# A change to a kernel

A Trainium2 kernel in raw Bass. Each change is traced through the code before it is run; then its result is given, and at the end why.

## The inputs

The reference program's inputs, by name, type and shape:

~~~text
x: float32 [8, 1024, 512]
cond_1024: float32 [8, 512]
L0_cond_Wqkv: float32 [512, 1536]
L0_cond_bqkv: float32 [1536]
L0_cond_Wproj: float32 [512, 512]
L0_cond_bproj: float32 [512]
L0_cond_W1: float32 [512, 2048]
L0_cond_b1: float32 [2048]
L0_cond_W2: float32 [2048, 512]
L0_cond_b2: float32 [512]
L0_cond_Wt: float32 [512, 3072]
L0_cond_bt: float32 [3072]
L0_cond_g1: float32 [512]
L0_cond_be1: float32 [512]
L0_cond_g2: float32 [512]
L0_cond_be2: float32 [512]
L1_cond_w_proj: float32 [1024, 512]
L1_cond_b_proj: float32 [1024]
L1_cond_rms_weight: float32 [512]
~~~

## The kernel

This version passes the check below. Parts that the changes do not touch are left out, as marked.

~~~python
import numpy as np
from contextlib import ExitStack
import concourse.bass as bass
from concourse import mybir
def build_block(nc, t, out):
    fp32 = mybir.dt.float32
    fp32r = mybir.dt.float32r
    ALU = mybir.AluOpType
    ACT = mybir.ActivationFunctionType
    AX = mybir.AxisListType
    class Lane:
        def __init__(self, done):
            self.done, self.count, self.todo, self.waited = done, 0, [], {}
        def put(self, make, after=(), signal=True):
            self.hold(after)
            if signal:
                self.count += 1
                self.todo.append(lambda e: make(e).then_inc(self.done, 1))
            else:
                self.todo.append(make)
            return (self.done, self.count)
        def hold(self, after):
            for sem, value in after:
                if self.waited.get(sem.name, 0) < value:
                    self.waited[sem.name] = value
                    self.todo.append(lambda e, s=sem, v=value: e.wait_ge(s, v))
        def move(self, dst, src, arrival, after=()):
            self.hold(after)
            arrival.value += 16
            dst, src = (v.bitcast(fp32) if v.dtype == fp32r else v for v in (dst, src))
            self.todo.append(lambda e: e.dma_start(dst, src).then_inc(arrival.sem, 16))
            return (arrival.sem, arrival.value)
        def run(self, engine):
            for make in self.todo:
                make(engine)
    class Arrival:
        def __init__(self, sem):
            self.sem, self.value = sem, 0
    class Ring:
        def __init__(self, buffers):
            self.buffers, self.free, self.turn = buffers, [[] for _ in buffers], 0
        def take(self):
            i = self.turn % len(self.buffers)
            self.turn += 1
            return i, self.buffers[i], self.free[i]
    B, L, D = t["x"].shape
    P = 128
    H, HD = 16, 32
    MLP = t["W1"].shape[1]
    KD = D // P
    KM = MLP // P
    CH = 512
    NCH = L // CH
    TT = CH // P
    NG = H * HD // P
    GH = P // HD
    KT = L // P
    LN_EPS, RMS_EPS, Q_EPS = 1e-5, 1e-6, 1e-5
    SCALE = float(HD) ** -0.5
    ROUND = 12582912.0
    whole = ExitStack()
    with whole:
        def sem(name):
            return whole.enter_context(nc.semaphore(name))
        ALIGN = 32
        holes = [[(nc.sbuf_base + ALIGN - 1) // ALIGN * ALIGN, nc.sbuf_top // ALIGN * ALIGN]]
        def place(name, shape, dt=fp32, top=False):
            size = -(-int(np.prod(shape[1:])) * 4 // ALIGN) * ALIGN
            fits = [x for x in holes if x[1] - x[0] >= size]
            assert fits, f"no room for {name}: {size} bytes, holes {holes}"
            if top:
                fits[-1][1] -= size
                at = fits[-1][1]
            else:
                at = fits[0][0]
                fits[0][0] += size
            return nc.alloc_sbuf_tensor_at(name, shape, dt, offset=at), (at, at + size)
        def give_back(ranges):
            cuts = sorted([list(x) for x in ranges] + [x for x in holes if x[0] < x[1]])
            holes[:] = []
            for lo, hi in cuts:
                if holes and holes[-1][1] == lo:
                    holes[-1][1] = hi
                else:
                    holes.append([lo, hi])
        class Region:
            def __init__(self, top=False):
                self.ranges, self.top = [], top
            def __call__(self, name, shape, dt=fp32):
                view, span = place(name, shape, dt, self.top)
                self.ranges.append(span)
                return view
            def close(self):
                give_back(self.ranges)
                self.ranges = []
# ... lines 96 to 100 left out
        def arrival(name):
            arrivals.append(Arrival(sem(name)))
            return arrivals[-1]
        def everything():
            return ([(l.done, l.count) for l in lanes if l.count]
                    + [(a.sem, a.value) for a in arrivals if a.value])
        qk_dram = nc.dram_tensor("qk_parts", (B, 2, 2 * D, L), fp32, kind="Internal").ap()
        v_dram = nc.dram_tensor("v_rows", (B, L, D), fp32, kind="Internal").ap()
        x1_dram = nc.dram_tensor("x_after_attention", (B, L, D), fp32, kind="Internal").ap()
        rows_dram = nc.dram_tensor("cond_rows", (6, B, D), fp32, kind="Internal").ap()
        GATE1, GATE1_BIAS, GATE2, GATE2_BIAS, RMS_SCALE, RMS_SHIFT = range(6)
        psum = whole.enter_context(nc.psum_tensor("psum", [P, 8, 512], fp32))
# ... lines 113 to 122 left out
        t_ones = pool.put(lambda e: e.memset(ones[:, :], 1.0))
        def three_pass(dst, terms, after, between=None):
            parts = []
            for lh, ll, rh, rl in terms:
# ... lines 127 to 135 left out
            return token
        def split_weights(raw, hi, lo, after, subtract=None):
            t_hi = act.put(lambda e: e.activation(hi, raw, ACT.Copy), after=after)
            t_lo = (subtract or dve).put(lambda e: e.tensor_tensor(lo, raw, hi.bitcast(fp32), ALU.subtract),
                           after=list(after) + [t_hi])
            return [t_hi, t_lo]
# ... lines 142 to 160 left out
        SIDE_BANK = 2
# ... lines 162 to 165 left out
        RAW = 3 * D // 2
# ... lines 167 to 185 left out
        for name, at, n in (("bt", 0, 24), ("g1", 24, 4), ("be1", 28, 4), ("g2", 32, 4),
                            ("be2", 36, 4), ("bqkv", 40, 8), ("b1", 48, KM)):
# ... lines 188 to 192 left out
        def load_wqkv(n):
            loads = []
            for k in range(KD):
                i_r, raw, free = wqkv_raw.take()
                loads.append(sp.move(raw[:, :], t["Wqkv"][k * P:(k + 1) * P,
                                                          n * RAW:(n + 1) * RAW],
                                     a_wraw[i_r], after=free))
            return loads
        def split_wqkv(n, loads):
            cut = slice(n * RAW, (n + 1) * RAW)
            for k in range(KD):
                t_s = split_weights(wqkv_raw.buffers[k][:, :], wqkv_hi[:, k, cut],
                                    wqkv_lo[:, k, cut], [loads[k]])
                wqkv_raw.free[k] = t_s
                t_wqkv[n] += t_s
# ... lines 208 to 216 left out
        mm_banks.free[0] = [t_siluT]
# ... lines 218 to 221 left out
        mm_banks.free[1] = [t_cols]
        def norm_vectors(half):
            bank = SIDE_BANK
            for j in range(2 * KD):
# ... lines 226 to 231 left out
            view = psum[:, bank, 0:2 * KD * B].rearrange("p (s k b) -> p s k b", s=2, k=KD)
            def col(at):
                return cols[:, at:at + KD].unsqueeze(2).to_broadcast([P, KD, B])
            bt_at = BT + half * 3 * KD
# ... lines 236 to 281 left out
        def next_side():
            while side_work and next(side_work[0], "end") == "end":
                side_work.pop(0)
        WR = t["w_proj"].shape[0] // P
        sq = sbq = Region()
        a_wp, a_cq, a_ob = arrival("a_wp"), arrival("a_cq"), arrival("a_out_bias")
        def quantise():
# ... lines 289 to 385 left out
            for n in range(2):
# ... lines 387 to 395 left out
                t_emb.append(t_e)
            t_e = dve.put(lambda e: e.scalar_tensor_tensor(
                emb[:, 0, :], emb[:, 0, :], 1.0, out_bias[:, 2, :], ALU.add, ALU.mult),
                after=[t_emb[0]])
            sp.move(rows_dram[4:6, :, :].rearrange("n b d -> b n d"), emb[:, :, :], a_rows,
                    after=[t_e, t_emb[1]])
            side_done.extend(everything())
            sq.close()
            yield
        side_work.append(quantise())
        def normalise(x_tile, xn_tile, st, mo, inv, t_in, after, eps=LN_EPS):
# ... lines 407 to 409 left out
            for i in range(TT):
                t_s2 = dve.put(lambda e, i=i: e.bn_aggr(mo[:, i, :], st[:, i, :]), after=[t_s])
            t_v = dve.put(lambda e: e.tensor_scalar(inv[:, :], mo[:, :, 1], eps, None, ALU.add),
                          after=[t_s2])
            t_v = dve.put(lambda e: e.reciprocal(inv[:, :], inv[:, :]), after=[t_v])
            t_q = act.put(lambda e: e.activation(inv[:, :], inv[:, :], ACT.Sqrt), after=[t_v])
            return [dve.put(lambda e, i=i: e.tensor_scalar(
                xn_tile[:, i, :], x_tile[:, i, :], mo[:, i, 0:1], inv[:, i:i + 1],
                ALU.subtract, ALU.mult), after=[t_q] + after) for i in range(TT)]
        PARTS = 3 * HD
        ROWS = PARTS + 2
        SMAX, ST, PV_BANK, DEN_BANK = (0, 1, 2), (3, 4, 5), 6, 7
        early = Region(top=True)
        wproj_region = Region(top=True)
        k_stack, q_stack, v_group = [], [], []
        t_ones_rows, t_wproj, prob_sum_read = [], [], []
        a_k = [arrival(f"a_k{i}") for i in range(2)]
        a_q = [arrival(f"a_q{i}") for i in range(3)]
        a_m = [arrival(f"a_m{i}") for i in range(3)]
        a_vg = [arrival(f"a_vg{i}") for i in range(2)]
        XR = 4
        a_xr = [arrival(f"a_xr{i}") for i in range(XR)]
        a_x1 = [arrival(f"a_x1{i}") for i in range(2)]
        a_g = [arrival(f"a_g{i}") for i in range(2)]
        a_wp2 = arrival("a_wproj")
        N_MAX = GH * TT * NCH
        MAXIMA = (14, 0, 9, 9)
        LEAD = MAXIMA[-1]
        def set_ones_rows(i):
            t_ones_rows.append(pool.put(lambda e: e.memset(
                k_stack[i][PARTS:ROWS, :, :].bitcast(fp32), 1.0)))
            pool.hold([t_ones_rows[i]])
        units = [(b, g, h) for b in range(B) for g in range(NG) for h in range(NCH)]
        NU = len(units)
        PER_B = NG * NCH
        k_free, q_free, vg_free = [[], []], [[], [], []], [[], []]
        t_k, t_q, t_vg, t_m, t_g = {}, {}, {}, {}, {}
        def load_group(G):
            b, g = divmod(G, NG)
            at = D + g * P
            for n, part in enumerate((0, 1, 0)):
                t_k[G] = sp.move(
                    k_stack[G % 2][n * HD:(n + 1) * HD, :, :],
                    qk_dram[b, part, at:at + P, :].rearrange("(h d) t -> d h t", h=GH),
                    a_k[G % 2], after=k_free[G % 2])
            t_vg[G] = sp.move(
                v_group[G % 2][:, :, :],
                v_dram[b, :, g * P:(g + 1) * P].rearrange("(k p) f -> p k f", p=P),
                a_vg[G % 2], after=vg_free[G % 2])
        def load_q(u):
            b, g, h = units[u]
            for n, part in enumerate((0, 0, 1)):
                t_q[u] = sp.move(
                    q_stack[u % 3][n * HD:(n + 1) * HD, :, :],
                    qk_dram[b, part, g * P:(g + 1) * P, h * CH:(h + 1) * CH]
                    .rearrange("(h d) t -> d h t", h=GH),
                    a_q[u % 3], after=q_free[u % 3])
        gates_read = [[], []]
        def load_gates(b):
            for n, kind in enumerate((GATE1, GATE1_BIAS)):
                t_g[b] = sp.move(gates[b % 2][:, n, :], rows_dram[kind, b].partition_broadcast(P),
                                 a_g[b % 2], after=gates_read[b % 2])
        smax_banks = Ring(list(SMAX))
        st_banks = Ring(list(ST))
        def smax_tile(u, n):
            b, g, _ = units[u]
            G = b * NG + g
            h, rest = divmod(n, TT * NCH)
            i, kh = divmod(rest, NCH)
            i_b, bank, free = smax_banks.take()
            q, k = q_stack[u % 3], k_stack[G % 2]
            t_mm = pe.put(lambda e: e.matmul(
                psum[:, bank, :], q[0:PARTS, h, i * P:(i + 1) * P],
                k[0:PARTS, h, kh * CH:(kh + 1) * CH], start=True, stop=True),
                after=free + [t_k[G], t_q[u]])
            t_r = dve.put(lambda e: e.reduce_max(max_part[:, n:n + 1], psum[:, bank, :], AX.X),
                          after=[t_mm] + max_part_read)
            smax_banks.free[i_b] = [t_r]
            return t_r
        max_part_read, max_q_read, negmax_read, to_send = [], [], [], []
        def gather_max(u, t_last):
            t_c = dve.put(lambda e: e.tensor_reduce(
                max_q[:, :], max_part[:, :].rearrange("p (n k) -> p n k", k=NCH), axis=AX.X,
                op=ALU.max), after=[t_last] + max_q_read)
            max_part_read[:] = [t_c]
            to_send.append((u, t_c))
        def send_max():
            u, t_c = to_send.pop()
            i_b, bank, free = smax_banks.take()
            t_tr = pe.put(lambda e: e.transpose(psum[0:GH * TT, bank, 0:P], max_q[:, :],
                                                ident[:, :]), after=free + [t_c])
            max_q_read[:] = [t_tr]
            t_hi = dve.put(lambda e: e.tensor_scalar(
                negmax_hi[:, :], psum[0:GH * TT, bank, 0:P], -1.0, None, ALU.mult),
                after=[t_tr] + negmax_read)
            t_lo = dve.put(lambda e: e.scalar_tensor_tensor(
                negmax_lo[:, :], psum[0:GH * TT, bank, 0:P], -1.0,
                negmax_hi[:, :].bitcast(fp32), ALU.mult, ALU.subtract), after=[t_hi])
            smax_banks.free[i_b] = [t_lo]
            for n, m in enumerate((negmax_hi, negmax_lo)):
                row = q_stack[u % 3][PARTS + n:PARTS + n + 1, :, :]
                t_m[u] = sp.move(row, m[:, :], a_m[u % 3],
                                 after=[t_hi, t_lo] + q_free[u % 3])
            negmax_read[:] = [t_m[u]]
        maxima_done = []
        def next_maximum():
            u, n = divmod(len(maxima_done), N_MAX)
            if u < NU:
                maxima_done.append(smax_tile(u, n))
                if n == N_MAX - 1:
                    gather_max(u, maxima_done[-1])
# ... lines 521 to 523 left out
        def load_x(c):
            if c < n_chunks:
                t_x[c] = sp.move(x_bufs[c % 2][:, :, :], x_chunk[c], a_x[c % 2],
                                 after=x_read[c % 2])
        def norm1(c):
            if c < n_chunks:
                t_xn[c] = normalise(x_bufs[c % 2], xn, stats, moments, inv_std, [t_x[c]], xn_read)
                x_read[c % 2] = t_xn[c]
                xn_read[:] = []
        def feature_block(c, f):
# ... lines 534 to 551 left out
            t_hi = act.put(lambda e: e.activation(hi[:, f, :], full[:, :], ACT.Copy),
                           after=[t_f] + hT.free[i_h])
            t_lo = dve.put(lambda e: e.tensor_tensor(
                lo[:, f, :], full[:, :], hi[:, f, :].bitcast(fp32), ALU.subtract),
                after=[t_hi] + hT.free[i_h])
            h_full.free[i_f] = [t_lo]
            t_h.setdefault(c, []).extend([t_hi, t_lo])
        norm1(0)
        split_wqkv(0, wqkv_loads)
# ... lines 561 to 568 left out
        for c in range(n_chunks):
            b, half = divmod(c, NCH)
            i_h = c % 2
            hi, lo = hT.buffers[i_h]
# ... lines 573 to 575 left out
            if c == n_chunks - 2:
                while side_work:
                    next_side()
                for lane in (act, dve, pool, sp):
                    lane.hold(side_done)
                k_stack.append(early("k_stack0", [ROWS, GH, L], fp32r))
                q_stack += [early(f"q_stack{i}", [ROWS, GH, CH], fp32r) for i in range(2)]
                v_group.append(early("v_group0", [P, KT, P]))
                max_part = early("max_part", [P, N_MAX])
                max_q = early("max_q", [P, GH * TT])
                negmax_hi = early("negmax_hi", [GH * TT, P], fp32r)
                negmax_lo = early("negmax_lo", [GH * TT, P], fp32r)
                prob_sum = early("prob_sum", [P, GH, CH])
                wproj_hi = wproj_region("wproj_hi", [P, KD, D], fp32r)
                wproj_lo = wproj_region("wproj_lo", [P, KD, D], fp32r)
                set_ones_rows(0)
                load_group(0)
                load_q(0)
                load_q(1)
                t_raw = sp.move(prob_sum[:, :, :],
                                t["Wproj"].rearrange("(k p) n -> p k n", p=P), a_wp2)
            if last_chunk:
                smax_banks.free[0], smax_banks.free[1] = tr_banks.free
                smax_banks.free[2] = bank_free[SIDE_BANK]
                t_wproj += split_weights(prob_sum[:, :, :], wproj_hi[:, :, :],
                                         wproj_lo[:, :, :], [t_raw])
                prob_sum_read[:] = t_wproj
            for j in range(2 * KD):
                i_mm, bank, free = mm_banks.take()
                t_mm = three_pass(psum[:, bank, :], [
                    (wqkv_hi[:, k, j * P:(j + 1) * P], wqkv_lo[:, k, j * P:(j + 1) * P],
                     hi[:, k, :], lo[:, k, :]) for k in range(KD)],
                    after=free + t_h[c] + t_wqkv[(j + 1) * P > RAW],
                    between=next_maximum if last_chunk else None)
                i_o, o, o_free = qk_out.take()
                bias = cols[:, BQK + j:BQK + j + 1]
                t_a = act.put(lambda e, o=o, bank=bank, bias=bias: e.activation(
                    o[:, 0, :], psum[:, bank, :], ACT.Identity, bias=bias),
                    after=[t_mm, t_cols] + o_free)
                t_b = dve.put(lambda e, o=o, bank=bank, bias=bias: e.scalar_tensor_tensor(
                    o[:, 1, :], psum[:, bank, :], bias, o[:, 0, :].bitcast(fp32),
                    ALU.add, ALU.subtract), after=[t_a] + o_free)
                mm_banks.free[i_mm] = [t_b]
                t_st = sp.move(qk_dram[b, :, j * P:(j + 1) * P, half * CH:(half + 1) * CH]
                               .rearrange("s p t -> p s t"), o[:, :, :], a_qk[i_o],
                               after=[t_a, t_b])
# ... lines 622 to 628 left out
            if last_chunk:
                send_max()
            for i in range(TT):
                i_mm, bank, free = mm_banks.take()
# ... lines 633 to 647 left out
        s1.close()
        for lane in (act, dve, pool, sp):
            lane.hold(s1_done)
        for i in range(len(ST)):
            st_banks.free[i] = mm_banks.free[i]
        s2 = sb = Region()
        k_stack.append(sb("k_stack1", [ROWS, GH, L], fp32r))
        set_ones_rows(1)
        q_stack.append(sb("q_stack2", [ROWS, GH, CH], fp32r))
        v_group.append(sb("v_group1", [P, KT, P]))
        probs = [sb(f"probs{i}", [P, GH, 2, CH]) for i in range(3)]
        project_region = Region(top=True)
        sb = project_region
        attn = [None, None]
        attn[(B - 1) % 2] = sb("attn_last", [P, NG, L])
        attn[B % 2] = s2("attn_other", [P, NG, L])
        attn_hi = [sb(f"attn_hi{i}", [P, NG, P], fp32r) for i in range(2)]
        attn_lo = [sb(f"attn_lo{i}", [P, NG, P], fp32r) for i in range(2)]
        x_res = [sb(f"x_res{i}", [P, D]) for i in range(XR)]
        x1_out = [sb(f"x1_out{i}", [P, D]) for i in range(2)]
        gates = [None, None]
        gates[(B - 1) % 2] = sb("gates_last", [P, 2, D])
        gates[B % 2] = s2("gates_other", [P, 2, D])
        den_inv = sb("den_inv", [P, CH])
        weighted = [sb(f"weighted{i}", [P, CH]) for i in range(2)]
        probs_read = [[], [], []]
        attn_hi_read = [[], []]
        attn_read = [[], []]
        attn_done = {}
        pv_free, den_free = list(mm_banks.free[3]), list(mm_banks.free[4])
        x1_read = [[], []]
        xr_read = [[] for _ in range(XR)]
        t_xr = {}
        def load_x_res(n):
            b, i = divmod(n, KT)
            t_xr[n] = sp.move(x_res[n % XR][:, :], t["x"][b, i * P:(i + 1) * P, :], a_xr[n % XR],
                              after=xr_read[n % XR])
        def project(n, ready=None):
            b, i = divmod(n, KT)
            src = attn[b % 2]
            cut = slice(i * P, (i + 1) * P)
            hi, lo = attn_hi[n % 2], attn_lo[n % 2]
            read = attn_hi_read[n % 2]
            t_hi = act.put(lambda e: e.activation(hi[:, :, :], src[:, :, cut], ACT.Copy),
                           after=(ready or attn_done[b]) + read)
            t_lo = dve.put(lambda e: e.tensor_tensor(
                lo[:, :, :], src[:, :, cut], hi[:, :, :].bitcast(fp32), ALU.subtract),
                after=[t_hi] + read)
            if i == KT - 1:
                attn_read[b % 2] = [t_hi, t_lo]
            t_xg = pool.put(lambda e: e.tensor_tensor(
                x_res[n % XR][:, :], x_res[n % XR][:, :], gates[b % 2][:, 1, :], ALU.add),
                after=[t_xr[n], t_g[b]])
            bank_of = []
            def first_half():
                i_b, bank, free = smax_banks.take()
                bank_of.extend((i_b, bank))
                products(range(KD // 2), free + [t_hi, t_lo] + t_wproj)
            def products(blocks, after):
                for k in blocks:
                    for a, w in ((hi, wproj_hi), (hi, wproj_lo), (lo, wproj_hi)):
                        last = k == KD - 1 and a is lo
                        t_mm = pe.put(lambda e, k=k, a=a, w=w, last=last: e.matmul(
                            psum[:, bank_of[1], :], a[:, k, :], w[:, k, :],
                            start=(k == 0 and a is hi and w is wproj_hi), stop=last),
                            after=after, signal=last)
                return t_mm
            def second_half():
                i_b, bank = bank_of
                t_mm = products(range(KD // 2, KD), ())
                attn_hi_read[n % 2] = [t_mm]
                o = x1_out[n % 2]
                t_y = dve.put(lambda e: e.tensor_tensor(
                    o[:, :], psum[:, bank, :], gates[b % 2][:, 0, :], ALU.mult),
                    after=[t_mm, t_g[b]] + x1_read[n % 2])
                smax_banks.free[i_b] = [t_y]
                t_x1 = dve.put(lambda e: e.tensor_tensor(
                    o[:, :], o[:, :], x_res[n % XR][:, :], ALU.add), after=[t_y, t_xg])
                xr_read[n % XR] = [t_x1]
                if i == KT - 1:
                    gates_read[b % 2] = [t_x1]
                x1_read[n % 2] = [sp.move(x1_dram[b, i * P:(i + 1) * P, :], o[:, :], a_x1[n % 2],
                                          after=[t_x1])]
            return first_half, second_half
        def slot(u, s):
            return (u * (KT // 2) + s) % len(probs)
        def value_products(u, s, j):
            b, g, _ = units[u]
            G = b * NG + g
            kt = 2 * s + j
            pb = probs[slot(u, s)]
            for h in range(GH):
                t_pv = pe.put(lambda e, h=h: e.matmul(
                    psum[h * HD:(h + 1) * HD, PV_BANK, :],
                    v_group[G % 2][:, kt, h * HD:(h + 1) * HD], pb[:, h, j, :],
                    start=(kt == 0), stop=(kt == KT - 1)),
                    after=(t_p[s] + [t_vg[G]] + pv_free) if h == 0 else (),
                    signal=(h == GH - 1))
            return t_pv
        load_gates(0)
        STEPS = KT // 2
        SUMMED = STEPS - 1
        LAST = KT // 2 - 1
        PROJ_LAG = PER_B + 1
        t_weighted, t_den = {}, {}
        weighted_read = [[], []]
        def sum_probs(u, s, t_p):
            pb = probs[slot(u, s)]
            if s == 0:
                t_sum = pool.put(lambda e: e.tensor_tensor(
                    prob_sum[:, :, :], pb[:, :, 0, :], pb[:, :, 1, :], ALU.add),
                    after=t_p + prob_sum_read)
            else:
                for j in range(2):
                    t_sum = pool.put(lambda e, j=j: e.tensor_tensor(
                        prob_sum[:, :, :], prob_sum[:, :, :], pb[:, :, j, :], ALU.add),
                        after=t_p + t_summed)
                    t_summed[:] = [t_sum]
            t_summed[:] = [t_sum]
        t_summed = []
        def denominators(u, n, last):
            term = prob_sum[:, :, :] if last else probs[slot(u, LAST)][:, :, n, :]
            for h in range(GH):
                t = pe.put(lambda e, h=h: e.matmul(
                    psum[h * HD:(h + 1) * HD, DEN_BANK, :], ones[:, :], term[:, h, :],
                    start=(n == 0), stop=last),
                    after=(t_summed if last else ()) or [t_ones] + den_free,
                    signal=(h == GH - 1))
            t_den[u] = t
            if last:
                prob_sum_read[:] = [t]
            else:
                probs_read[slot(u, LAST)] = probs_read[slot(u, LAST)] + [t]
        def normalise_attention(u):
            b, g, half = units[u]
            t_i = dve.put(lambda e: e.reciprocal(den_inv[:, :], psum[:, DEN_BANK, :]),
                          after=[t_den[u]])
            den_free[:] = [t_i]
            t_n = dve.put(lambda e: e.tensor_tensor(
                attn[b % 2][:, g, half * CH:(half + 1) * CH], weighted[u % 2][:, :],
                den_inv[:, :], ALU.mult), after=[t_i, t_weighted[u]] + attn_read[b % 2])
            weighted_read[u % 2] = [t_n]
            attn_done[b] = [t_n]
        for u, (b, g, half) in enumerate(units):
            G = b * NG + g
            if half == 0 and (G + 1) * NCH < NU:
                load_group(G + 1)
            if u + 2 < NU:
                load_q(u + 2)
            if u % PER_B == 1 and b >= 1:
                load_gates(b)
            tile = u - PROJ_LAG
            if tile >= 0:
                load_x_res(tile)
            t_p = {}
            for s in range(STEPS):
                pb = probs[slot(u, s)]
                t_p[s] = []
                def scores(h, s=s, pb=pb):
                    q, k = q_stack[u % 3], k_stack[G % 2]
                    for j in range(2):
                        kt = 2 * s + j
                        i_b, bank, free = st_banks.take()
                        t_mm = pe.put(lambda e, bank=bank, kt=kt: e.matmul(
                            psum[:, bank, :], k[0:ROWS, h, kt * P:(kt + 1) * P],
                            q[0:ROWS, h, :], start=True, stop=True),
                            after=free + [t_m[u], t_q[u], t_k[G], t_ones_rows[G % 2]])
                        t_e = act.put(lambda e, bank=bank, j=j: e.activation(
                            pb[:, h, j, :], psum[:, bank, :], ACT.Exp, scale=SCALE),
                            after=[t_mm] + probs_read[slot(u, s)])
                        st_banks.free[i_b] = [t_e]
                    t_p[s].append(t_e)
                    if s == LAST and h == GH - 1:
                        q_free[u % 3] = [t_mm]
                        if half == NCH - 1:
                            k_free[G % 2] = [t_mm]
                def values(s=s):
                    for j in range(2):
                        t_pv = value_products(u, s - 1, j)
                    probs_read[slot(u, s - 1)] = [t_pv] + t_summed
                def previous_denominators():
                    for n in range(3):
                        denominators(u - 1, n, n == 2)
                score = [lambda h=h: scores(h) for h in range(GH)]
                if s == 0:
                    middle = [previous_denominators] if u > 0 else []
                else:
                    middle = [values]
                last = []
                if s == 1:
                    if u > 0:
                        normalise_attention(u - 1)
                    if tile >= 0:
                        first_half, second_half = project(tile)
                        middle.append(first_half)
                        last.append(second_half)
                items = score[:2] + middle + score[2:] + last
                for n, item in enumerate(items):
                    item()
                    if to_send:
                        send_max()
                    for _ in range(MAXIMA[s] * n // len(items), MAXIMA[s] * (n + 1) // len(items)):
                        next_maximum()
                if s < SUMMED:
                    sum_probs(u, s, t_p[s])
            for j in range(2):
                t_pv = value_products(u, LAST, j)
            probs_read[slot(u, LAST)] = [t_pv]
            if half == NCH - 1:
                vg_free[G % 2] = [t_pv]
            t_weighted[u] = act.put(lambda e, u=u: e.activation(
                weighted[u % 2][:, :], psum[:, PV_BANK, :], ACT.Copy),
                after=[t_pv] + weighted_read[u % 2])
            pv_free[:] = [t_weighted[u]]
        tail = list(range(NU - PROJ_LAG, B * KT))
        assert tail[0] >= TT, "stage 3 starts with a chunk that the tail would write"
        before_last = attn_done[B - 1]
        for tile in tail[:XR]:
            load_x_res(tile)
        first_half, second_half = project(tail[0])
        denominators(NU - 1, 0, False)
        denominators(NU - 1, 1, False)
        first_half()
        second_half()
        load_x_res(tail[XR])
        denominators(NU - 1, 2, True)
        s2_done = everything()
        halves = project(tail[1], before_last)
        normalise_attention(NU - 1)
        for region in (s2, early):
            region.close()
        for lane in (act, dve, pool, sp):
            lane.hold(s2_done)
        s3 = sb = Region()
        HB = 2
        NPC = KM // HB
        w1_hi, w1_lo, w2_hi, w2_lo = [], [], [], []
        w_raw_region = Region(top=True)
        w_raw = Ring([w_raw_region(f"w_raw{i}", [P, HB * D]) for i in range(3)])
        a_wr = [arrival(f"a_wr{i}") for i in range(3)]
        t_w1, t_w2 = [], []
        def piece_buffers(count):
            for _ in range(count):
                n = len(w1_hi)
                for part, name in ((w1_hi, "w1_hi"), (w1_lo, "w1_lo")):
                    part.append(s3(f"{name}{n}", [P, KD, HB * P], fp32r))
                for part, name in ((w2_hi, "w2_hi"), (w2_lo, "w2_lo")):
                    part.append(s3(f"{name}{n}", [P, HB, D], fp32r))
        def load_weights(m):
            n, which = divmod(m, 2)
            i_r, raw, free = w_raw.take()
            at = n * HB
            if which == 0:
                view = raw[:, :].rearrange("p (a b) -> p a b", a=KD)
                src = t["W1"].rearrange("(k p) m -> p k m", p=P)[:, :, at * P:(at + HB) * P]
                hi, lo, done = w1_hi, w1_lo, t_w1
            else:
                view = raw[:, :].rearrange("p (a b) -> p a b", a=HB)
                src = t["W2"].rearrange("(k p) m -> p k m", p=P)[:, at:at + HB, :]
                hi, lo, done = w2_hi, w2_lo, t_w2
            t_r = sp.move(view, src, a_wr[i_r], after=free)
            def split():
                t_s = split_weights(view, hi[n][:, :, :], lo[n][:, :, :], [t_r], pool)
                w_raw.free[i_r] = t_s
                done.append(t_s)
            return split
        pieces = iter(range(2 * NPC))
        loaded = []
        def next_weights():
            while len(loaded) < len(w_raw.buffers):
                m = next(pieces, None)
                if m is None:
                    break
                loaded.append(load_weights(m))
            loaded.pop(0)()
# ... lines 923 to 938 left out
        ACC = (0, 1, 2, 3)
# ... lines 940 to 947 left out
        def load_x1(c):
            b, half = divmod(c, NCH)
            t_x1[c] = sp.move(x1[c % 2][:, :, :],
                              x1_dram[b, half * CH:(half + 1) * CH, :]
                              .rearrange("(t p) d -> p t d", p=P), a_x1r[c % 2],
                              after=x1_free[c % 2] + x1_written)
        def load_rows3(b):
            for n in range(4):
                t_rows3[b] = sp.move(rows3[:, n, :],
                                     rows_dram[GATE2 + n, b].partition_broadcast(P), a_r3,
                                     after=rows3_free)
        def add_bias(c):
            b = c // NCH
            return pool.put(lambda e: e.tensor_tensor(
                x1[c % 2][:, :, :], x1[c % 2][:, :, :],
                rows3[:, 1, :].unsqueeze(1).to_broadcast([P, TT, D]), ALU.add),
                after=[t_rows3[b]] + t_norm[c])
# ... lines 965 to 1048 left out
        def norm2(c):
            t_norm[c] = normalise(x1[c % 2], xn_mlp, stats, moments, inv_std, [t_x1[c]], xn_read)
        def transpose_h(c, blocks=range(KD)):
            b = c // NCH
            if blocks[0] == 0:
                t_h[c] = []
                xn_read[:] = []
            for f in blocks:
                i_tr, bank, free = tr_banks.take()
                for i in range(TT):
                    t_tr = pe.put(lambda e, i=i, f=f, bank=bank: e.transpose(
                        psum[:, bank, i * P:(i + 1) * P], xn_mlp[:, i, f * P:(f + 1) * P],
                        ident[:, :]), after=t_norm[c] + free, signal=(i == TT - 1))
                xn_read.append(t_tr)
                i_w, w, w_free = work.take()
                t_f = dve.put(lambda e, f=f, bank=bank, w=w: e.tensor_scalar(
                    w[:, :], psum[:, bank, :], ln_scale[:, 1, f, b:b + 1],
                    ln_shift[:, 1, f, b:b + 1], ALU.mult, ALU.add),
                    after=[t_tr] + t_ln2 + w_free)
                tr_banks.free[i_tr] = [t_f]
                t_hi = act.put(lambda e, f=f, w=w: e.activation(
                    h_hi[:, f, :], w[:, :], ACT.Copy), after=[t_f] + h_free)
                t_lo = dve.put(lambda e, f=f, w=w: e.tensor_tensor(
                    h_lo[:, f, :], w[:, :], h_hi[:, f, :].bitcast(fp32), ALU.subtract),
                    after=[t_hi] + h_free)
                work.free[i_w] = [t_lo]
                t_h[c] += [t_hi, t_lo]
        load_x1(0)
        loaded.append(load_weights(next(pieces)))
        tr_banks.free[:] = st_banks.free[1:3]
        up_banks.free[:] = [list(pv_free), list(den_free)]
        for n, tile in enumerate(tail[1:], 1):
            now = halves
            if n + 1 < len(tail):
                after_it = tail[n + 1]
                halves = project(after_it, before_last if after_it % KT < KT // 2 else None)
            for part in now:
                part()
            if n + XR < len(tail):
                load_x_res(tail[n + XR])
            if n == 3:
                norm2(0)
            if n in (5, 6):
                transpose_h(0, range(2 * n - 10, 2 * n - 8))
            if len(t_w2) < NPC // 2:
                next_weights()
        for m in range(TT - 1):
            acc_free[m] = smax_banks.free[m]
        acc_free[TT - 1] = st_banks.free[0]
        tail_done = everything()
        load_rows3(0)
        x1_written += tail_done
        for region in (wproj_region, project_region):
            region.close()
        while len(t_w2) < NPC // 2:
            next_weights()
        piece_buffers(NPC - NPC // 2)
        for c in range(n_chunks + 1):
            b, half = divmod(c, NCH)
            live = c < n_chunks
            if live and c > 0:
                transpose_h(c)
            for down in lag:
# ... lines 1112 to 1115 left out
            if live:
                for i in range(KM):
                    if c == 0 and i >= 2 and len(t_w2) < NPC:
                        if i == 2:
                            for lane in (act, dve, pool):
                                lane.hold(tail_done)
                        next_weights()
# ... lines 1123 to 1154 left out
        def _(engine):
            sp.run(engine)
        @block.scalar
        def _(engine):
            act.run(engine)
        @block.vector
        def _(engine):
            dve.run(engine)
        @block.gpsimd
        def _(engine):
            pool.run(engine)
        @block.tensor
        def _(engine):
            pe.run(engine)
_SHORT = {"cond_1024": "cond"}
def kernel(**inputs):
# ... lines 1171 to 1174 left out
    for name, a in inputs.items():
# ... lines 1176 to 1178 left out
        tensors[short] = nc.dram_tensor(f"in_{short}", a.shape, mybir.dt.from_np(a.dtype),
                                        kind="ExternalInput").ap()
    x = arrays["in_x"]
    out = nc.dram_tensor("out_0", x.shape, mybir.dt.from_np(x.dtype), kind="ExternalOutput").ap()
# ... lines 1183 to 1186 left out
~~~

## The check

Each version is built for the chip and then run in the instruction-level simulator with its race detector on. The run must end, and the outputs must be finite and agree with the reference within bounds. A version can fail by a data race, a semaphore race, a deadlock, NaN or inf, wrong values, a read of memory that it has not written, or a refusal by the build. The simulator fills memory that was never written with NaN and refuses most reads of bytes that still belong to an earlier tile.

## Change 1, to the kernel above

~~~diff
--- before.py
+++ after.py
@@ -433,8 +433,8 @@
         a_g = [arrival(f"a_g{i}") for i in range(2)]
         a_wp2 = arrival("a_wproj")
         N_MAX = GH * TT * NCH
-        MAXIMA = (14, 0, 9, 9)
-        LEAD = MAXIMA[-1]
+        STEPS = KT // 2
+        LEAD = N_MAX // STEPS
         def set_ones_rows(i):
             t_ones_rows.append(pool.put(lambda e: e.memset(
                 k_stack[i][PARTS:ROWS, :, :].bitcast(fp32), 1.0)))
@@ -682,7 +682,7 @@
             b, i = divmod(n, KT)
             t_xr[n] = sp.move(x_res[n % XR][:, :], t["x"][b, i * P:(i + 1) * P, :], a_xr[n % XR],
                               after=xr_read[n % XR])
-        def project(n, ready=None):
+        def project(n, ready=None, ring=None):
             b, i = divmod(n, KT)
             src = attn[b % 2]
             cut = slice(i * P, (i + 1) * P)
@@ -698,29 +698,31 @@
             t_xg = pool.put(lambda e: e.tensor_tensor(
                 x_res[n % XR][:, :], x_res[n % XR][:, :], gates[b % 2][:, 1, :], ALU.add),
                 after=[t_xr[n], t_g[b]])
-            bank_of = []
-            def first_half():
-                i_b, bank, free = smax_banks.take()
-                bank_of.extend((i_b, bank))
-                products(range(KD // 2), free + [t_hi, t_lo] + t_wproj)
-            def products(blocks, after):
-                for k in blocks:
+            used = []
+            def multiply():
+                i_b, bank, free = ring.take() if ring else (None, DEN_BANK, den_free)
+                t_mm = products(bank, free + [t_hi, t_lo] + t_wproj)
+                attn_hi_read[n % 2] = [t_mm]
+                used.extend((i_b, bank, t_mm))
+            def products(bank, after):
+                for k in range(KD):
                     for a, w in ((hi, wproj_hi), (hi, wproj_lo), (lo, wproj_hi)):
                         last = k == KD - 1 and a is lo
                         t_mm = pe.put(lambda e, k=k, a=a, w=w, last=last: e.matmul(
-                            psum[:, bank_of[1], :], a[:, k, :], w[:, k, :],
+                            psum[:, bank, :], a[:, k, :], w[:, k, :],
                             start=(k == 0 and a is hi and w is wproj_hi), stop=last),
                             after=after, signal=last)
                 return t_mm
-            def second_half():
-                i_b, bank = bank_of
-                t_mm = products(range(KD // 2, KD), ())
-                attn_hi_read[n % 2] = [t_mm]
+            def residual():
+                i_b, bank, t_mm = used
                 o = x1_out[n % 2]
                 t_y = dve.put(lambda e: e.tensor_tensor(
                     o[:, :], psum[:, bank, :], gates[b % 2][:, 0, :], ALU.mult),
                     after=[t_mm, t_g[b]] + x1_read[n % 2])
-                smax_banks.free[i_b] = [t_y]
+                if ring:
+                    ring.free[i_b] = [t_y]
+                else:
+                    den_free[:] = [t_y]
                 t_x1 = dve.put(lambda e: e.tensor_tensor(
                     o[:, :], o[:, :], x_res[n % XR][:, :], ALU.add), after=[t_y, t_xg])
                 xr_read[n % XR] = [t_x1]
@@ -728,7 +730,7 @@
                     gates_read[b % 2] = [t_x1]
                 x1_read[n % 2] = [sp.move(x1_dram[b, i * P:(i + 1) * P, :], o[:, :], a_x1[n % 2],
                                           after=[t_x1])]
-            return first_half, second_half
+            return multiply, residual
         def slot(u, s):
             return (u * (KT // 2) + s) % len(probs)
         def value_products(u, s, j):
@@ -741,11 +743,10 @@
                     psum[h * HD:(h + 1) * HD, PV_BANK, :],
                     v_group[G % 2][:, kt, h * HD:(h + 1) * HD], pb[:, h, j, :],
                     start=(kt == 0), stop=(kt == KT - 1)),
-                    after=(t_p[s] + [t_vg[G]] + pv_free) if h == 0 else (),
+                    after=(t_p[u, s] + [t_vg[G]] + pv_free) if h == 0 else (),
                     signal=(h == GH - 1))
             return t_pv
         load_gates(0)
-        STEPS = KT // 2
         SUMMED = STEPS - 1
         LAST = KT // 2 - 1
         PROJ_LAG = PER_B + 1
@@ -780,14 +781,35 @@
                 probs_read[slot(u, LAST)] = probs_read[slot(u, LAST)] + [t]
         def normalise_attention(u):
             b, g, half = units[u]
-            t_i = dve.put(lambda e: e.reciprocal(den_inv[:, :], psum[:, DEN_BANK, :]),
-                          after=[t_den[u]])
-            den_free[:] = [t_i]
+            pieces = 4
+            for n in range(pieces):
+                cut = slice(n * CH // pieces, (n + 1) * CH // pieces)
+                t_i = dve.put(lambda e, cut=cut: e.reciprocal(
+                    den_inv[:, cut], psum[:, DEN_BANK, cut]), after=[t_den[u]] + den_inv_read)
+                if n == pieces - 1:
+                    den_free[:] = [t_i]
+                yield
             t_n = dve.put(lambda e: e.tensor_tensor(
                 attn[b % 2][:, g, half * CH:(half + 1) * CH], weighted[u % 2][:, :],
                 den_inv[:, :], ALU.mult), after=[t_i, t_weighted[u]] + attn_read[b % 2])
+            den_inv_read[:] = [t_n]
             weighted_read[u % 2] = [t_n]
             attn_done[b] = [t_n]
+            yield
+        den_inv_read = []
+        def last_values(u):
+            for j in range(2):
+                t_pv = value_products(u, LAST, j)
+            probs_read[slot(u, LAST)] = [t_pv]
+            b, g, half = units[u]
+            if half == NCH - 1:
+                vg_free[(b * NG + g) % 2] = [t_pv]
+            t_weighted[u] = act.put(lambda e: e.activation(
+                weighted[u % 2][:, :], psum[:, PV_BANK, :], ACT.Copy),
+                after=[t_pv] + weighted_read[u % 2])
+            pv_free[:] = [t_weighted[u]]
+        residuals = []
+        t_p = {}
         for u, (b, g, half) in enumerate(units):
             G = b * NG + g
             if half == 0 and (G + 1) * NCH < NU:
@@ -799,10 +821,10 @@
             tile = u - PROJ_LAG
             if tile >= 0:
                 load_x_res(tile)
-            t_p = {}
+            normal, halves = [], []
             for s in range(STEPS):
                 pb = probs[slot(u, s)]
-                t_p[s] = []
+                t_p[u, s] = []
                 def scores(h, s=s, pb=pb):
                     q, k = q_stack[u % 3], k_stack[G % 2]
                     for j in range(2):
@@ -816,64 +838,75 @@
                             pb[:, h, j, :], psum[:, bank, :], ACT.Exp, scale=SCALE),
                             after=[t_mm] + probs_read[slot(u, s)])
                         st_banks.free[i_b] = [t_e]
-                    t_p[s].append(t_e)
+                    t_p[u, s].append(t_e)
                     if s == LAST and h == GH - 1:
                         q_free[u % 3] = [t_mm]
                         if half == NCH - 1:
                             k_free[G % 2] = [t_mm]
-                def values(s=s):
-                    for j in range(2):
-                        t_pv = value_products(u, s - 1, j)
-                    probs_read[slot(u, s - 1)] = [t_pv] + t_summed
-                def previous_denominators():
-                    for n in range(3):
-                        denominators(u - 1, n, n == 2)
-                score = [lambda h=h: scores(h) for h in range(GH)]
-                if s == 0:
-                    middle = [previous_denominators] if u > 0 else []
-                else:
-                    middle = [values]
-                last = []
-                if s == 1:
-                    if u > 0:
-                        normalise_attention(u - 1)
-                    if tile >= 0:
-                        first_half, second_half = project(tile)
-                        middle.append(first_half)
-                        last.append(second_half)
-                items = score[:2] + middle + score[2:] + last
-                for n, item in enumerate(items):
-                    item()
-                    if to_send:
-                        send_max()
-                    for _ in range(MAXIMA[s] * n // len(items), MAXIMA[s] * (n + 1) // len(items)):
+                def values(j, s=s):
+                    t_pv = value_products(u, s - 1, j)
+                    if j == 1:
+                        probs_read[slot(u, s - 1)] = [t_pv] + t_summed
+                def step_work(half_step):
+                    at = (s, half_step)
+                    if at == (0, 0) and u > 0:
+                        last_values(u - 1)
+                        if residuals:
+                            residuals.pop()()
+                    if at == (0, 1) and u > 0:
+                        denominators(u - 1, 0, False)
+                        denominators(u - 1, 1, False)
+                    if at == (1, 0) and u > 0:
+                        denominators(u - 1, 2, True)
+                        normal.append(normalise_attention(u - 1))
+                    if at == (1, 0):
+                        sum_probs(u, 0, t_p[u, 0])
+                    if s > 0 and s < 3:
+                        values(half_step)
+                    if at == (3, 0):
+                        values(0)
+                        values(1)
+                        if tile >= 0:
+                            halves.extend(project(tile))
+                    if s > 0 and at != (1, 0) and normal:
+                        next(normal[0])
+                    if at == (3, 1):
+                        normal.clear()
+                        if tile >= 0:
+                            halves.pop(0)()
+                            residuals.append(halves.pop())
+                for half_step in range(2):
+                    for part in (0, 1):
                         next_maximum()
-                if s < SUMMED:
-                    sum_probs(u, s, t_p[s])
-            for j in range(2):
-                t_pv = value_products(u, LAST, j)
-            probs_read[slot(u, LAST)] = [t_pv]
-            if half == NCH - 1:
-                vg_free[G % 2] = [t_pv]
-            t_weighted[u] = act.put(lambda e, u=u: e.activation(
-                weighted[u % 2][:, :], psum[:, PV_BANK, :], ACT.Copy),
-                after=[t_pv] + weighted_read[u % 2])
-            pv_free[:] = [t_weighted[u]]
+                        if part == 0:
+                            scores(2 * half_step)
+                        else:
+                            if to_send:
+                                send_max()
+                            scores(2 * half_step + 1)
+                        next_maximum()
+                        if part == 0:
+                            step_work(half_step)
+                if 0 < s < SUMMED:
+                    sum_probs(u, s, t_p[u, s])
         tail = list(range(NU - PROJ_LAG, B * KT))
         assert tail[0] >= TT, "stage 3 starts with a chunk that the tail would write"
         before_last = attn_done[B - 1]
         for tile in tail[:XR]:
             load_x_res(tile)
-        first_half, second_half = project(tail[0])
+        multiply, residual = project(tail[0], ring=smax_banks)
+        last_values(NU - 1)
+        residuals.pop()()
         denominators(NU - 1, 0, False)
         denominators(NU - 1, 1, False)
-        first_half()
-        second_half()
+        multiply()
+        residual()
         load_x_res(tail[XR])
         denominators(NU - 1, 2, True)
         s2_done = everything()
-        halves = project(tail[1], before_last)
-        normalise_attention(NU - 1)
+        halves = project(tail[1], before_last, smax_banks)
+        for _ in normalise_attention(NU - 1):
+            pass
         for region in (s2, early):
             region.close()
         for lane in (act, dve, pool, sp):
@@ -1081,7 +1114,8 @@
             now = halves
             if n + 1 < len(tail):
                 after_it = tail[n + 1]
-                halves = project(after_it, before_last if after_it % KT < KT // 2 else None)
+                halves = project(after_it, before_last if after_it % KT < KT // 2 else None,
+                                 smax_banks)
             for part in now:
                 part()
             if n + XR < len(tail):
~~~

### Trace

1. The diff, hunk by hunk.
   - `MAXIMA` goes. `STEPS` moves up and `LEAD = N_MAX // STEPS`.
   - `project` gains `ring`. Its two halves become `multiply` (the whole chain) and `residual`. Without a ring it uses `DEN_BANK` (7) and `den_free`.
   - `value_products` reads `t_p[u, s]`.
   - `normalise_attention` becomes a generator: four reciprocal pieces, one multiply, `den_inv_read`.
   - `last_values` is new. It takes over the kt 6, 7 products, `probs_read`, `vg_free`, `t_weighted` and `pv_free`.
   - The unit loop is reordered through `step_work`. The last values of u-1 and the residual of the previous tile move into unit u.
   - The tail calls `last_values`, `residuals.pop()()` and the generator, and passes `smax_banks`.

2. Sizes. NG = 512/128 = 4, GH = 4, TT = 4. The old `MAXIMA` sums to 32 and N_MAX = 16·NCH, so NCH = 2, L = 1024, KT = 8, STEPS = 4, LAST = 3, PER_B = 8, PROJ_LAG = 9. The assertion `tail[0] >= TT` needs B ≥ 2; B = 2 is used here as a guess, so NU would be 16.

3. Maxima. LEAD falls from 9 to 8. Each step now calls `next_maximum` 2·2·2 = 8 times. If 32 + 8 = 40 precede unit 0 (the lines using `LEAD` are left out), three steps bring 64, which completes unit 1 at the end of step 2. `send_max` then runs in step 3 before the second `scores`. `max_part_read` already holds the gather, so the three maxima of unit 2 issued in between wait for it. `t_m[1]` exists before unit 1 starts. This closes.

4. Bank 7. At (0,0) the residual sets `den_free[:] = [t_y]`. At (0,1) `denominators(u-1, 0, False)` waits on that, and at (1,0) the last term follows. The generator advances at (1,1), (2,0), (2,1), (3,0) and (3,1): five advances for four pieces and the multiply. Piece 3, at (3,0), sets `den_free`, and `multiply` at (3,1) waits on it. No quadrant of the bank ever has two open accumulation groups. The Trainium skill warns that a second `first_mm` would clear the first group's bits; that does not arise.

5. `den_inv`. The next unit's pieces wait on `den_inv_read = [t_n]`, and `t_n` waits on the last `t_i`. Closed.

6. `prob_sum`. `sum_probs(u, 0, ...)` now sits at (1,0), after `denominators(u-1, 2, True)` has set `prob_sum_read`. At that call `t_summed` still names the sum of step 2 of u-1. Steps 1 and 2 are summed at their ends. Closed.

7. `probs`. The slot is (4u+s)%3. Step 3 reuses the slot of step 0. `probs_read` for that slot is set at (1,1) from `[t_pv] + t_summed`, after the sum of step 0 was queued at (1,0). The LAST slot of u-1 is next written in step 2 of u. Its products (0,0) and its two denominator terms (0,1) are recorded before then. Closed.

8. `pv_free`. `last_values(u-1)` at (0,0) sets it, and the first product of unit u comes at (1,0). Closed.

9. `v_group`: which token protects the buffer when it is reloaded? `load_group(G + 1)` is called at the head of a unit with `half == 0`, and its last move has `after=vg_free[G % 2]`. Previously `vg_free` was set at the end of the preceding unit. Now `vg_free[(b * NG + g) % 2] = [t_pv]` is in `last_values`, called by `if at == (0, 0) and u > 0:`, which is after the head of the unit.

10. By hand.
    - u = 0: G = 0 and `load_group(1)` fills `v_group[1]`, never used before. This is harmless.
    - u = 1: `half` is 1, so no group is loaded. Products for kt 0..5 are issued; kt 6 and 7 are not yet queued.
    - u = 2: G = 1 and `load_group(2)` targets `v_group[0]` while `vg_free[0]` is still `[]`. Only afterwards does `last_values(1)` queue kt 6 and 7, which read `v_group[0][:, 6, ...]` and `v_group[0][:, 7, ...]`.

11. Does another wait on the SP lane cover it? The three K moves before it carry `after=k_free[0]`, the token of unit 1's last score matmul. On PE, kt 6 and 7 of unit 1 come later: after that matmul, some maxima and the first scores of unit 2. Reaching the count of the earlier matmul says nothing about them. No other wait in that `load_group` names PE, and `load_q(4)` comes after it. On the reading side, `t_vg[0]` is the old value of `a_vg[0]` and was already waited for, so `hold` adds nothing. The DMA write of group 2's V and PE's reads of group 0's V have no order.

12. Does timing make it harmless? The last products also need unit 1's final exponentials through `t_p[1, 3]`, so the DMA may land first and kt 6, 7 would use group 2's rows. Even if they win, no semaphore orders the two, and the detector compares order. The same happens at u = 4, 6 and so on: the token then names a group used two reloads earlier.

13. `q_stack` and `k_stack`. `q_free` and `k_free` are still set by `scores` in the same unit's step 3, before the next unit's head. Closed.

14. `x_res` with the deferred residual: is `xr_read` current in the tail? Unit 15 projects tile 6 (buffer 6 % 4 = 2) and leaves its residual in `residuals`. With step 2's guess the tail then runs `for tile in tail[:XR]: load_x_res(tile)` with tiles 7, 8, 9, 10. Tile 10 would then also take buffer 2, with `xr_read[2]` still naming tile 2. `residuals.pop()()` comes only later. The DMA for tile 10 would then be ordered after neither the load of tile 6 nor its Pool addition nor its DVE read. This is a second data race. It also puts an unordered increment on `a_xr[2]` while Pool's wait for tile 6 may still be pending.

15. `attn`. For tile u-9, `attn_done[b]` is complete: the last normalisation of batch b falls in unit 8b+8 and the first `project` in 8b+9. In the tail, `before_last` names unit NU-2, which covers the first half of the rows. Closed.

16. Operands. The DVE reciprocal of a 128-column PSUM slice, and PE writing bank 7 from SBUF operands, are forms already used by this kernel with larger or equal extents. No buffer grows.

17. Weighing. The `v_group` reload comes first, at u = 2, and holds on every schedule because the wait list is empty when the DMA is queued. The `x_res` race comes at the end. Neither is a deadlock, since in both a wait is missing. The semaphore concern on `a_xr[2]` is also late. The forecast is a data race on `v_group[0]`: group 2's load against the last value products of unit 1.

Verdict before the run: it fails with a data race (chance of passing: 3 in 100).

### Result

The version failed with a data race.

~~~text
RaceCondition: Single-core race (core 0)
READ(v_group0_103) without proper synchronization with prior op WRITE(v_group0_103) that updates a_vg0 to 32, but this READ only waited on a_vg0 >= 16. The prior op is SDMA packets on HWDGE queue of SP (qSPDynamicHW) engines 0,1,2,3,4,5,6,7,8,9,10,11,12,13,14,15 (#272 on engine 0).
Prior Instruction I-854 :  SP DMACopy out=[dt.float32@v_group0_103_set:[[1024, 128], [128, 8], [1, 128]]] in=[dt.float32@v_rows_set+256:[[512, 128], [65536, 8], [1, 128]]] queue=qSPDynamicHW mode=Copy oob_is_err=True cce_op=AluOpType.bypass single_packet=False ant_dge_precooked=True  update:S[a_vg0]+=16
Current Instruction I-22575 :  PE Matmult wait:S[act_done]>=291 out=[dt.float32@psum_set+3072:[[4096, 32], [1, 512]]] in=[dt.float32@probs1_115_set:[[4096, 128], [1, 512]], dt.float32@v_group0_103_set+768:[[1024, 128], [1, 32]]] start_tensor_calc=False stop_tensor_calc=False tile_size=(128, 32) tile_position=(0, 0) 
~~~

## Trying a fix

Steps 9 to 12 found it: the write taking `a_vg0` to 32 is `load_group(2)`; the matmul, offset 768 (`kt` 6), waited only for 16. The reload belongs after `last_values(u - 1)`. Step 14's `x_res` slip, and `gates_read` for B above 2, are mended too.

~~~diff
--- before.py
+++ after.py
@@ -813,9 +813,7 @@
         for u, (b, g, half) in enumerate(units):
             G = b * NG + g
-            if half == 0 and (G + 1) * NCH < NU:
-                load_group(G + 1)
             if u + 2 < NU:
                 load_q(u + 2)
-            if u % PER_B == 1 and b >= 1:
+            if u % PER_B == 2 and b >= 1:
                 load_gates(b)
             tile = u - PROJ_LAG
@@ -854,4 +852,6 @@
                         if residuals:
                             residuals.pop()()
+                    if at == (0, 0) and half == 0 and (G + 1) * NCH < NU:
+                        load_group(G + 1)
                     if at == (0, 1) and u > 0:
                         denominators(u - 1, 0, False)
@@ -893,9 +893,9 @@
         assert tail[0] >= TT, "stage 3 starts with a chunk that the tail would write"
         before_last = attn_done[B - 1]
+        residuals.pop()()
         for tile in tail[:XR]:
             load_x_res(tile)
         multiply, residual = project(tail[0], ring=smax_banks)
         last_values(NU - 1)
-        residuals.pop()()
         denominators(NU - 1, 0, False)
         denominators(NU - 1, 1, False)
~~~

`vg_free` now names the `kt` 7 product of unit u-1 when `load_group` reads it, and `xr_read` names the last deferred tile before the tail's tiles are loaded. SP waits longer for PE, but that product needs only earlier SP work; maxima of group G+1 start in step 3, after `t_k[G + 1]` exists. No space or count changes. The remaining risk is a left-out line that uses `LEAD`, or another fault hidden by this race. Chance of passing: 85 in 100.

The patched version passed the check.

The run confirms that the patched version passes; it was not run on a chip. Moving `load_group` cures the race. The moved `residuals.pop()()` and `PER_B == 2` were not tested alone. Given up: K moves and the tail's first three tiles now queue later than their free lists require. Moving only the V load and deferring only the tail's fourth tile would keep both early. The change otherwise stays whole.

## Why change 1 failed

The deciding rule is in the Trainium skill's architecture page: engines run independently, ordered only by semaphores. A wait therefore protects a reload only if it names the last read or something ordered after that read. Before the change, `vg_free` was set at the end of the preceding unit, before the next head called `load_group`. A chip is exposed too: kt 6 and 7 can multiply group 2's V rows (not run).

The trace in hindsight. The forecast was right, and steps 9 to 11 decided it.

Step 12 is false on u = 4: "the token then names a group used two reloads earlier". At the head of u = 4 `vg_free[1]` is still `[]`, because `last_values(3)` sets it later in that unit; at u = 6 the token names group 0.

Step 2's "B = 2 is used" is a wrong guess: x is [8, 1024, 512], so B = 8 and NU = 64, and the pair of step 14 is tiles 54 and 58; the fault at u = 2 does not depend on it. Step 3 rests on the left-out use of `LEAD`.

The second fault, that of step 14, is there in the code, but no run showed it. The patched version lacks it: `residuals.pop()()` comes before the loads of `tail[:XR]`. The trace did not look at `gates_read`, which the deferred residual also sets late; that matters only for B above 2, as here.

To carry over. When a buffer's last reads are deferred into the next loop trip, check that every reload, in the loop and in the tail, is queued after the line that records those reads in its free list, or is held by another wait that is ordered after them; a list read earlier is empty or names an older occupant.
